# A change to a kernel

A Trainium2 kernel in raw Bass. Each change is traced through the code before it is run; then its result is given, and at the end why.

## The inputs

The reference program's inputs, by name, type and shape:

~~~text
x: float32 [16, 512, 512]
adj: float32 [16, 512, 512]
L0_gnn_router_w: float32 [512, 4]
L0_gnn_router_b: float32 [4]
L0_gnn_expert_w: float32 [4, 512, 512]
L0_gnn_bn_gamma: float32 [4, 512]
L0_gnn_bn_beta: float32 [4, 512]
L1_gnn_Wq: float32 [512, 512]
L1_gnn_Wk: float32 [512, 512]
L1_gnn_Wv: float32 [512, 512]
L1_gnn_Wo: float32 [512, 512]
~~~

## The kernel

This version passes the check below. Parts that the changes do not touch are left out, as marked.

~~~python
from contextlib import ExitStack
import concourse.bass as bass
from concourse import mybir
P = 128
ALU = mybir.AluOpType
ACT = mybir.ActivationFunctionType
AX = mybir.AxisListType
F32 = mybir.dt.float32
F32R = mybir.dt.float32r
U32 = mybir.dt.uint32
B, N, H = 16, 512, 512
NT = N // P
E = 4
HEADS, HD = 16, 32
G = HEADS // NT
J = 4
STEPS = G * NT
EPS = 1e-5
LOWEST = -3.0e38
QSCALE = float(H) ** -0.5 / 2.0
PARTS = ((0, 0), (0, 1), (1, 0))
SLOTS = ([("k", 2, 0)]
         + [("o", 0, -1), ("o", 1, -1), ("o", 2, -1), ("q", 2, 0), ("o", 3, -1), ("k", 3, 0), ("q", 3, 0)]
         + [("v", 0, 1), ("v", 1, 1), ("v", 2, 1), ("k", 0, 1), ("q", 0, 1), ("v", 3, 1), ("k", 1, 1), ("q", 1, 1)])
AHEAD = STEPS // 2
O_STEPS = {s: i for s, (kind, i, _) in enumerate(SLOTS) if kind == "o"}
O_ADDED = {s + 1: i for s, i in O_STEPS.items()}
O_NORMED = {s + 2: i for s, i in O_STEPS.items()}
X_LOADS = {2: 0, 4: 1, 5: 2, 6: 3}
Y_STEPS = {5: 0, 6: 1, 7: 2, 8: 3}
RELU_STEPS = {1: (0,), 2: (1, 2), 3: (3,)}
Y_NORMED = {s + 1: i for s, i in Y_STEPS.items()}
XT_EARLY, XT_MIDDLE = {8: 0, 9: 1}, {9: 2, 10: 3}
OT_STEPS = {0: 3, 6: 0, 8: 1, 12: 2}
ACT_COPIES_3 = (3, 4, 5, 6)
def copies_act(b, s, n=0):
    return (3 * STEPS + len(ACT_COPIES_3)) * b + 3 * s + sum(x < s for x in ACT_COPIES_3) + n
def copies_dve(b, s):
    return (STEPS - len(ACT_COPIES_3)) * b + s - sum(x < s for x in ACT_COPIES_3)
def x1_tile(b, t):
    return (NT * (2 * b - 2) + t) % (NT + 1)
def residual_tile(b, t):
    return (NT * (2 * b + 1) + t) % (NT + 1)
def need(eng, sem, count):
    if not isinstance(count, int) or count > 0:
        eng.wait_ge(sem, count)
def f32(ap):
    return ap.bitcast(F32)
def gnn_program(nc, x, adj, adj_t, router_wt, router_b, expert_w, bn_gamma, bn_beta, WqT, WkT, WvT, WoT, out):
    outT_dram = nc.dram_tensor("outT_spill", [B, H, N], F32).ap()
    x1_dram = nc.dram_tensor("x1_spill", [B, N, H], F32).ap()
    def rows(dram, b):
        return dram[bass.ds(b, 1)].rearrange("o (t p) n -> p (o t) n", p=P)
    def row_tile(dram, b, t):
        return dram[bass.ds(b, 1), t * P:(t + 1) * P, :].rearrange("o p n -> p (o n)")
    with ExitStack() as ctx:
        sems = {}
        def sem(name):
            sems[name] = ctx.enter_context(nc.semaphore(name))
            return sems[name]
        def sb(stack, name, shape, dt=F32):
            return stack.enter_context(nc.sbuf_tensor(name, shape, dt))
        bank = [ctx.enter_context(nc.psum_tensor(f"bank{i}", [P, 512], F32)) for i in range(8)]
        ident = sb(ctx, "ident", [P, P])
# ... lines 65 to 67 left out
        wT = {m: [sb(ctx, f"w{m}T{p}", [P, NT, H], F32R) for p in range(2)] for m in "kqvo"}
# ... lines 69 to 109 left out
            prob = sb(l1, "prob", [P, 2, J, N])
# ... lines 111 to 113 left out
            stage = {m: [sb(l1, f"stage_{m}{p}", [P, N], F32R) for p in range(2)] for m in "kq"}
# ... lines 115 to 175 left out
        xT_lo = sem("xT_lo")
        dense_ps = {m: sem(f"dense_ps_{m}") for m in "kqvo"}
        stage_hi = {m: sem(f"stage_hi_{m}") for m in "kq"}
        stage_lo = {m: sem(f"stage_lo_{m}") for m in "kq"}
        packed = {m: sem(f"packed_{m}") for m in "kq"}
        v_done = sem("v_done")
        s_ps = sem("s_ps")
        s_max = sem("s_max")
        neg_done = sem("neg_done")
        exp_done = sem("exp_done")
        p_ps = sem("p_ps")
# ... lines 187 to 194 left out
        r_sb = sem("r_sb")
        o_norm = sem("o_norm")
        oT_hi = sem("oT_hi")
        oT_lo = sem("oT_lo")
# ... lines 199 to 208 left out
        s_bank = (bank[0], bank[1], bank[2], bank[0])
        dense_bank = (bank[3], bank[7])
        t_bank, pv_bank = bank[4:6], bank[6]
        def by_block(ps):
            return ps[:, :].rearrange("p (h n) -> p h n", n=P)
        first_y_bank = (bank[3], bank[0], bank[1], bank[2])
        first_xT_bank = (bank[7], bank[4], bank[5], bank[6])
        last_o_bank = (dense_bank[0], dense_bank[1], s_bank[1], s_bank[2])
        y_bank = {t: dense_bank[(s + 1) % 2] for s, t in Y_STEPS.items()}
        xT_bank = {t: dense_bank[s % 2] for s, t in XT_EARLY.items()}
        xT_bank.update({t: dense_bank[(s + 1) % 2] for s, t in XT_MIDDLE.items()})
        def wait_apart(eng, sem, count):
            if isinstance(count, int):
                need(eng, sem, count)
            else:
                count = eng.to_reg(count)
                eng.wait_ge(ident_zero, 1)
                eng.wait_ge(sem, count)
        def layer0_over(eng):
            eng.wait_ge(outT_ps, NT * B)
            eng.wait_ge(outT_sb, NT * B)
            eng.wait_ge(outT_kept, B)
            eng.wait_ge(outT_spilled, 16 * B)
        def iterations(body):
            for b in range(B):
                body(b, b % 2, b == 0, b == B - 1)
        def is_live(slot, first, last):
            rel = SLOTS[slot][2]
            return not (rel < 0 and first) and not (rel > 0 and last)
        block = ctx.enter_context(nc.Block())
        @block.sync
        def _(sp):
            def load0(b):
                wait_apart(sp, x_lo, b)
                wait_apart(sp, x_added, 3 * b)
                sp.dma_start(x_raw[:, :, :], rows(x, b)).then_inc(x_in, 16)
                wait_apart(sp, adjT_lo, b)
                sp.dma_start(adj_raw[:, :, :], rows(adj_t, b)).then_inc(adj_in, 16)
            def spill_outT(b):
                wait_apart(sp, outT_sb, NT * b + NT)
                sp.dma_start(rows(outT_dram, b), outT[:, :, :]).then_inc(outT_spilled, 16)
# ... lines 250 to 265 left out
            def load_adj(b, t, reused):
                if reused:
                    wait_apart(sp, s_max, 64 * (b - 1) + J * (12 + t) + J)
                sp.dma_start(adj_sb[:, t, :], row_tile(adj, b, t)).then_inc(adj1_in[t], 16)
            def load_yT(b, par):
                wait_apart(sp, pv_ps, 8 * (b - 1))
                sp.dma_start(v[:, par, :, :], rows(outT_dram, b)).then_inc(yT_in, 16)
            def pack(m, b, g):
                ring = g % 2
                wait_apart(sp, s_ps, 64 * b + 16 * (g - 1))
                dst = kp if m == "k" else qp
                for half, split in ((0, stage_hi[m]), (1, stage_lo[m])):
                    wait_apart(sp, split, NT * b + g + 1)
                    for part in ((half, half + 2) if m == "k" else (2 * half, 2 * half + 1)):
                        sp.dma_start(f32(dst[part * HD:(part + 1) * HD, ring, :, :]).rearrange("p j n -> p (j n)"),
                                     f32(stage[m][half][:, :])).then_inc(packed[m], 16)
            def spill_x1(b):
                wait_apart(sp, x1_done, NT * b + NT)
                for t in range(NT):
                    sp.dma_start(row_tile(x1_dram, b, t), z[:, x1_tile(b, t), :]).then_inc(x1_spilled, 16)
            def load_x1(b, last):
                sp.wait_ge(x1_spilled, 64 * (b + 1 if last else b + 2))
                sp.wait_ge(xT_ps, NT * (b + 1 if last else b + 2))
                for t in range(NT):
                    if t == 0 or last:
                        need(sp, out_stored[NT - 1 if t == 0 else t - 1], 16 * b)
                    sp.dma_start(z[:, residual_tile(b, t), :], row_tile(x1_dram, b, t)).then_inc(x1_back, 16)
            layer0_over(sp)
# ... lines 294 to 301 left out
            def batch(b, par, first, last):
                if not last:
                    load_yT(b + 1, 1 - par)
                for s in range(STEPS):
                    kind, i, rel = SLOTS[s]
                    if kind in "kq" and is_live(s, first, last):
                        pack(kind, b + rel, i)
                    if s == 9 and not last:
                        spill_x1(b + 1)
                    if s >= 12 and not last:
                        load_adj(b + 1, s - 12, True)
                    if s == 13:
                        load_x1(b, last)
# ... lines 315 to 318 left out
        def _(pool):
            nc.gpsimd.memset(ident[:, :], 0.0).then_inc(ident_zero, 1)
            pool.wait_ge(ident_zero, 1)
            nc.gpsimd.affine_select(out=ident[:, :], in_=ident[:, :], compare_op=ALU.not_equal, fill=1.0,
                                    base=0, pattern=[[-1, P]], channel_multiplier=1).then_inc(consts_made, 1)
            nc.gpsimd.memset(minus_half[:, :], -0.5).then_inc(consts_made, 1)
# ... lines 325 to 337 left out
            def layer_norm_rstd(which, b, t, mv_sem, eps_sem, rstd_sem):
                wait_apart(pool, mv_sem, NT * b + t + 1)
                nc.gpsimd.tensor_scalar(veps[:, which, t % 2, :], mv_ln[:, which, t % 2, 1:2], EPS, None,
                                        ALU.add).then_inc(eps_sem, 1)
                pool.wait_ge(eps_sem, NT * b + t + 1)
                nc.gpsimd.tensor_tensor(rstd[:, which, t % 2, :], veps[:, which, t % 2, :],
                                        minus_half[:, 0:1], ALU.pow).then_inc(rstd_sem, 1)
            def softmax_weights(b, g):
                ring = g % 2
                n = 3 * (G * b + g)
                wait_apart(pool, exp_done, 64 * b + 16 * g + 16)
                nc.gpsimd.tensor_scalar(is_512[:, :], row_sum[:, ring, :], float(N), None,
                                        ALU.is_equal).then_inc(live_chain, 1)
# ... lines 351 to 362 left out
            def store_out(b, t):
                wait_apart(pool, f_done, NT * b + t + 1)
                pool.dma_start(row_tile(out, b, t), z[:, residual_tile(b, t), :]).then_inc(out_stored[t], 16)
            def load_x(b, t, first):
                if t == 0:
                    pool.wait_ge(x1_spilled, 64 * b)
                    pool.wait_ge(xT_ps, NT * b)
                else:
                    need(pool, out_stored[t - 1], 16 * (b - 1))
                pool.dma_start(z[:, x1_tile(b, t), :], row_tile(x, b, t)).then_inc(x1_x_in[t], 16)
# ... lines 373 to 377 left out
            def batch(b, par, first, last):
                for s in range(STEPS):
                    if s in X_LOADS and not last:
                        load_x(b + 1, X_LOADS[s], first)
                    if s % NT == 3:
                        softmax_weights(b, s // NT)
                    if s in O_ADDED and not first:
                        layer_norm_rstd(1, b - 1, O_ADDED[s], f_mv, f_eps, f_rstd)
                    if s in O_NORMED and not first:
                        store_out(b - 1, O_NORMED[s])
                    if s in Y_STEPS and not last:
                        layer_norm_rstd(0, b + 1, Y_STEPS[s], y_mv, y_eps, y_rstd)
# ... lines 390 to 392 left out
            for t in range(NT):
                store_out(B - 1, t)
        @block.tensor
        def _(pe):
            mm = nc.tensor.matmul
            def z_tiles(b):
                pe.wait_ge(x_lo, b + 1)
                pe.wait_ge(adjT_lo, b + 1)
                for i in range(NT):
                    if i == 1:
                        score_product(b)
                    for mt in range(NT):
                        for n, (a, c) in enumerate(PARTS):
                            ins = mm(z_bank[i][:, :], x_part[a][:, mt, i * P:(i + 1) * P], adjT[c][:, mt, :],
                                     start=(mt == 0 and n == 0), stop=(mt == NT - 1 and n == 2))
                    ins.then_inc(z_ps, 1)
            def out_tile(b, i):
                if i == 0:
                    pe.wait_ge(sel_lo, b + 1)
                if i < 2:
                    need(pe, outT_sb, NT * (b - 1) + 3 + i)
                else:
                    pe.wait_ge(outT_sb, NT * b + i - 1)
                ps = out_bank[i % 2]
                for ht in range(NT):
                    if i == 0:
                        pe.wait_ge(z_lo, NT * b + ht + 1)
                    for n, (a, c) in enumerate(PARTS):
                        ins = mm(ps[:, :], w_sel[a][:, ht, i * P:(i + 1) * P], zT[c][:, ht, :],
                                 start=(ht == 0 and n == 0), stop=(ht == NT - 1 and n == 2))
                ins.then_inc(outT_ps, 1)
            def score_product(b):
                pe.wait_ge(scored, E * b + E)
                need(pe, route, 5 * b)
                mm(score_bank[0:1, 0:E], inv_n[:, :], score_part[:, :], start=True, stop=True).then_inc(score_ps, 1)
            pe.wait_ge(consts_made, 5 + E)
            z_tiles(0)
            def batch0(b):
                for i in range(NT):
                    out_tile(b, i)
                z_tiles(b + 1)
# ... lines 434 to 437 left out
            pe.wait_ge(route, 5 * B)
            nc.tensor.transpose(onehot_bank[:, B * E:B * E + 2 * E * NT], gb_rows[:, :], ident[0:2 * E * NT, 0:2 * E * NT])
            mm(onehot_bank[:, 0:B * E], ones_row[:, :], onehot_row[:, :, :].rearrange("p b e -> p (b e)"),
               start=True, stop=True).then_inc(onehot_ps, 1)
            for i in range(NT):
                out_tile(B - 1, i)
            def y_rows(b, t, ps, par):
                pe.wait_ge(yT_relu, NT * b + NT)
                for kt in range(NT):
                    ins = nc.tensor.transpose(ps[:, kt * P:(kt + 1) * P],
                                              v[:, par, kt, t * P:(t + 1) * P], ident[:, :])
                ins.then_inc(y_ps, 1)
            def x1_transpose(b, t, ps):
                pe.wait_ge(x1_done, NT * b + t + 1)
                for ht in range(NT):
                    ins = nc.tensor.transpose(ps[:, ht * P:(ht + 1) * P],
                                              z[:, x1_tile(b, t), ht * P:(ht + 1) * P], ident[:, :])
                ins.then_inc(xT_ps, 1)
            def dense(kind, b, i, tiles, ps):
                if kind == "o" and i == 0:
                    pe.wait_ge(oT_lo, NT * b + tiles[-1] + 1)
                if kind == "v" and tiles[0] == 0:
                    pe.wait_ge(xT_lo, NT * b + i + 1)
                if kind == "k" and i == 0 and tiles[0] == 0:
                    pe.wait_ge(xT_lo, NT * b + NT)
                for t in tiles:
                    for n, (a, c) in enumerate(PARTS):
                        if kind in "kq":
                            w, m = wT[kind][a][:, t, i * P:(i + 1) * P], xT[c][:, t, :]
                        elif kind == "v":
                            w, m = xT[a][:, t, i * P:(i + 1) * P], wT["v"][c][:, t, :]
                        else:
                            w, m = oT[a][:, t, i * P:(i + 1) * P], wT["o"][c][:, t, :]
                        ins = mm(ps[:, :], w, m, start=(t == 0 and n == 0), stop=(t == NT - 1 and n == 2))
                if tiles[-1] == NT - 1:
                    ins.then_inc(dense_ps[kind], 1)
            def scores(b, s, heads):
                g, t = s // NT, s % NT
                if t == 0 and heads[0] == 0:
                    for m in "kq":
                        pe.wait_ge(packed[m], 64 * (NT * b + g + 1))
                if heads[0] == 0:
                    need(pe, s_max, 64 * b + J * s)
                else:
                    pe.wait_ge(s_max, 64 * b + J * s + 1)
                for j in heads:
                    mm(s_bank[j][:, :], qp[:, g % 2, j, t * P:(t + 1) * P], kp[:, g % 2, j, :],
                       start=True, stop=True).then_inc(s_ps, 1)
            def weigh_v(b, s, par):
                g, t = s // NT, s % NT
                if s == 1:
                    pe.wait_ge(v_done, NT * b + NT)
                if t == 1:
                    need(pe, o_norm, G * b + g)
                pe.wait_ge(pT_act, copies_act(b, s + 1))
                pe.wait_ge(pT_dve, copies_dve(b, s + 1))
                for mt in range(NT):
                    for j in range(J):
                        c = (g * J + j) * HD
                        ins = mm(pv_bank[j * HD:(j + 1) * HD, (t - 1) * P:(t + 1) * P], v[:, par, mt, c:c + HD],
                                 probT[:, j, mt, :], start=(mt == 0), stop=(mt == NT - 1), skip_group_check=True)
                ins.then_inc(pv_ps, 1)
            def spread_recip(b, g):
                pe.wait_ge(wide_done, G * b + g + 1)
                for t in range(NT):
                    ins = nc.tensor.transpose(t_bank[0][:, t * P:(t + 1) * P],
                                              recip_wide[:, J * t:J * t + J, :].rearrange("p a d -> p (a d)"),
                                              ident[:, :])
                ins.then_inc(r_ps, 1)
            def prob_transpose(b, s, j):
                pe.wait_ge(exp_done, 64 * b + J * s + j + 1)
                for mt in range(NT):
                    ins = nc.tensor.transpose(t_bank[j % 2][:, mt * P:(mt + 1) * P],
                                              prob[:, s % 2, j, mt * P:(mt + 1) * P], ident[:, :])
                ins.then_inc(p_ps, 1)
            def t_bank_freed(n, b, s):
                if n == 0 or (s - 1) % STEPS in ACT_COPIES_3:
                    need(pe, pT_act, copies_act(b, s))
                else:
                    need(pe, pT_dve, copies_dve(b, s))
            pe.wait_ge(w_lo, 4)
            for t in range(NT):
                y_rows(0, t, first_y_bank[t], 0)
            pe.wait_ge(outT_sb, NT * B)
            pe.wait_ge(bn_chain, BN_BANK)
            for t in range(2):
                x1_transpose(0, t, first_xT_bank[t])
            for s in range(AHEAD, STEPS):
                kind, i, _ = SLOTS[s]
                if s in (AHEAD + 1, AHEAD + 2):
                    x1_transpose(0, s - AHEAD + 1, first_xT_bank[s - AHEAD + 1])
                if s == AHEAD:
                    pe.wait_ge(y_sum, 1)
                elif s == AHEAD + 1:
                    pe.wait_ge(xT_lo, 1)
                else:
                    pe.wait_ge(freed[SLOTS[s - 2][0]], SLOTS[s - 2][1] + 1)
                dense(kind, 0, i, range(NT), dense_bank[s % 2])
            scores(0, 0, (0, 1, 2))
            scores(0, 0, (3,))
            def batch(b, par, first, last):
                reader = [(freed[SLOTS[s][0]], NT * b + SLOTS[s][1] + 1) for s in (STEPS - 2, STEPS - 1)]
                for s in range(STEPS):
                    kind, i, rel = SLOTS[s]
                    there = is_live(s, first, last)
                    other = (s + 1) % 2
                    group_end = s % NT == 0 and not (first and s == 0)
                    late = s in XT_EARLY
                    def next_scores(heads):
                        if s + 1 < STEPS:
                            scores(b, s + 1, heads)
                        elif not last:
                            scores(b + 1, 0, heads)
                    def dense_half(half):
                        if there:
                            if half == 0:
                                pe.wait_ge(*reader[s % 2])
                            dense(kind, b + rel, i, (2 * half, 2 * half + 1), dense_bank[s % 2])
                    next_scores((0, 1, 2))
                    if s in XT_EARLY and not last:
                        pe.wait_ge(*reader[s % 2])
                        x1_transpose(b + 1, XT_EARLY[s], dense_bank[s % 2])
                        reader[s % 2] = (xT_lo, NT * (b + 1) + XT_EARLY[s] + 1)
                    if not late:
                        dense_half(0)
                    if last and s == STEPS - 1:
                        dense("o", b, 1, range(NT - 1), last_o_bank[1])
                    if group_end:
                        t_bank_freed(0, b, s)
                        spread_recip(b if s else b - 1, s // NT - 1 if s else G - 1)
                    next_scores((3,))
                    if s > 0 and s % 2 == 0:
                        weigh_v(b, s - 1, par)
                    elif s == 0 and not first:
                        weigh_v(b - 1, STEPS - 1, 1 - par)
                    if group_end:
                        pe.wait_ge(r_sb, G * b + s // NT)
                    if not group_end:
                        t_bank_freed(0, b, s)
                    prob_transpose(b, s, 0)
                    t_bank_freed(1, b, s)
                    prob_transpose(b, s, 1)
                    if s in Y_STEPS and not last:
                        pe.wait_ge(*reader[other])
                        y_rows(b + 1, Y_STEPS[s], dense_bank[other], 1 - par)
                        reader[other] = (y_sum, NT * (b + 1) + Y_STEPS[s] + 1)
                    if s in XT_MIDDLE and not last:
                        pe.wait_ge(*reader[other])
                        x1_transpose(b + 1, XT_MIDDLE[s], dense_bank[other])
                        reader[other] = (xT_lo, NT * (b + 1) + XT_MIDDLE[s] + 1)
                    if not late:
                        dense_half(1)
                    if last and s == STEPS - 2:
                        for n in range(2):
                            pe.wait_ge(*reader[n])
                        dense("o", b, 0, range(NT - 1), last_o_bank[0])
                    if last and s == STEPS - 1:
                        pe.wait_ge(s_max, 64 * B)
                        dense("o", b, 2, range(NT - 1), last_o_bank[2])
                    pe.wait_ge(pT_act, copies_act(b, s, 1))
                    prob_transpose(b, s, 2)
                    pe.wait_ge(pT_act, copies_act(b, s, 2))
                    prob_transpose(b, s, 3)
                    if late:
                        dense_half(0)
                        dense_half(1)
                    if there:
                        reader[s % 2] = (freed[kind], NT * (b + rel) + i + 1)
            iterations(batch)
            pe.wait_ge(pT_act, copies_act(B, 0))
            spread_recip(B - 1, G - 1)
            weigh_v(B - 1, STEPS - 1, 1)
            dense("o", B - 1, 3, range(NT - 1), last_o_bank[3])
            for i in range(NT):
                dense("o", B - 1, i, (NT - 1,), last_o_bank[i])
        @block.scalar
        def _(act):
            def copy(dst, src, scale=1.0):
                return nc.scalar.activation(dst, src, ACT.Copy, scale=scale)
            def split_x(b):
                act.wait_ge(x_in, 16 * b + 16)
                need(act, z_ps, NT * b)
                copy(x_part[0][:, :, :], x_raw[:, :, :]).then_inc(x_hi, 1)
            def adjT_high(b):
                act.wait_ge(adj_in, 16 * b + 16)
                need(act, z_ps, NT * b)
                copy(adjT[0][:, :, :], adj_raw[:, :, :]).then_inc(adjT_hi, 1)
            def pick_expert(b):
                wait_apart(act, route, 5 * b + 4)
                no = act.value_load(index8[0:1, 0:1], min_val=0, max_val=E - 1)
                need(act, outT_ps, NT * b)
                copy(w_sel[0][:, :, :],
                     expert[:, bass.ds(no, 1), :, :].rearrange("p o t n -> p (o t) n")).then_inc(sel_hi, 1)
            def z_high(b, t):
                act.wait_ge(z_ps, NT * b + t + 1)
                need(act, outT_ps, NT * b)
                copy(zT[0][:, t, :], z_bank[t][:, :]).then_inc(z_hi, 1)
            def z_and_expert(b):
                z_high(b, 0)
                pick_expert(b)
                for t in range(1, NT):
                    z_high(b, t)
            def copy_outT(b, tiles=range(NT)):
                for t in tiles:
                    act.wait_ge(outT_ps, NT * b + t + 1)
                    if t == 0:
                        need(act, outT_spilled, 16 * b)
                        need(act, outT_st, NT * b)
                    copy(outT[:, t, :], out_bank[t % 2][:, :]).then_inc(outT_sb, 1)
            def weight_high(i):
                act.wait_ge(raw_in, 16 * i + 16)
                m = "kqvo"[i]
                copy(wT[m][0][:, :, :], w_raw[:, :, :], QSCALE if m == "q" else 1.0).then_inc(w_hi, 1)
            split_x(0)
            adjT_high(0)
# ... lines 653 to 658 left out
            def batch0(b):
                split_x(b + 1)
                adjT_high(b + 1)
                copy_outT(b)
                z_and_expert(b + 1)
# ... lines 664 to 671 left out
            def relu_yT(b, t, par):
                if t == 0:
                    act.wait_ge(yT_in, 16 * b + 16)
                nc.scalar.activation(v[:, par, t, :], v[:, par, t, :], ACT.Relu,
                                     bias=bn_bias[:, bass.ds(b, 1), t:t + 1].rearrange("p o c -> p (o c)"),
                                     scale=bn_scale[:, bass.ds(b, 1), t:t + 1].rearrange("p o c -> p (o c)")).then_inc(yT_relu, 1)
            def xT_high(b, t, ps):
                act.wait_ge(xT_ps, NT * b + t + 1)
                need(act, dense_ps["q"], NT * b)
                copy(xT[0][:, :, t * P:(t + 1) * P], by_block(ps)).then_inc(xT_hi, 1)
            def dense_out(s, b, par):
                kind, i, _ = SLOTS[s]
                ps = dense_bank[s % 2]
                act.wait_ge(dense_ps[kind], NT * b + i + 1)
                if kind == "v":
                    if i == 0:
                        act.wait_ge(y_ps, NT * b + NT)
                    copy(v[:, par, i, :], ps[:, :]).then_inc(v_done, 1)
                else:
                    need(act, packed[kind], 64 * (NT * b + i))
                    copy(stage[kind][0][:, :], ps[:, :]).then_inc(stage_hi[kind], 1)
            def exp(b, s, j):
                g, t = s // NT, s % NT
                if j == 0:
                    act.wait_ge(neg_done, 16 * b + s + 1)
                    if t == 0:
                        need(act, wide_done, G * b + g - 1)
                nc.scalar.activation(prob[:, s % 2, j, :], prob[:, s % 2, j, :], ACT.Exp, scale=2.0,
                                     bias=neg_max[:, s % 2, j:j + 1],
                                     accum_out=row_sum[:, g % 2, J * t + j:J * t + j + 1]).then_inc(exp_done, 1)
            def copy_probT(b, s, j):
                act.wait_ge(p_ps, 64 * b + J * s + j + 1)
                copy(probT[:, j, :, s % 2 * P:(s % 2 + 1) * P], by_block(t_bank[j % 2])).then_inc(pT_act, 1)
            def copy_recip(b, g):
                act.wait_ge(r_ps, G * b + g + 1)
                need(act, oT_lo, G * b + g)
                copy(recip[:, :], t_bank[0][:, :]).then_inc(r_sb, 1)
            def oT_high(b, g):
                act.wait_ge(o_norm, G * b + g + 1)
                if g == 0:
                    need(act, dense_ps["o"], NT * b)
                copy(oT[0][:, g, :], recip[:, :]).then_inc(oT_hi, 1)
            act.wait_ge(bn_ready, 1)
            for t in range(NT):
                relu_yT(0, t, 0)
            for t in range(NT):
                xT_high(0, t, first_xT_bank[t])
            for s in range(AHEAD, STEPS):
                dense_out(s, 0, 0)
            for j in range(J):
                exp(0, 0, j)
            def batch(b, par, first, last):
                for s in range(STEPS):
                    nb, ns = (b, s + 1) if s + 1 < STEPS else (b + 1, 0)
                    ahead = not (last and ns == 0)
                    group_end = s % NT == 0 and not (first and s == 0)
                    gb, gg = (b, s // NT - 1) if s > 0 else (b - 1, G - 1)
                    if group_end:
                        copy_recip(gb, gg)
                    if s in XT_EARLY and not last:
                        xT_high(b + 1, XT_EARLY[s], xT_bank[XT_EARLY[s]])
                    copy_probT(b, s, 0)
                    copy_probT(b, s, 1)
                    if s in OT_STEPS and not (first and s == 0):
                        oT_high(b if s else b - 1, OT_STEPS[s])
                    if s in XT_MIDDLE and not last:
                        xT_high(b + 1, XT_MIDDLE[s], xT_bank[XT_MIDDLE[s]])
                    if ahead:
                        exp(nb, ns, 0)
                        exp(nb, ns, 1)
                    copy_probT(b, s, 2)
                    if s in ACT_COPIES_3:
                        copy_probT(b, s, 3)
                    kind, i, rel = SLOTS[s]
                    if kind != "o" and is_live(s, first, last):
                        dense_out(s, b + rel, 1 - par)
                    if ahead:
                        exp(nb, ns, 2)
                        exp(nb, ns, 3)
                    if s in RELU_STEPS and not last:
                        for t in RELU_STEPS[s]:
                            relu_yT(b + 1, t, 1 - par)
# ... lines 754 to 757 left out
        def _(dve):
            tt = nc.vector.tensor_tensor
            def low(dst, ps, hi):
                return tt(dst, ps, f32(hi), ALU.subtract)
            def sum_x(b):
                dve.wait_ge(x_in, 16 * b + 16)
                tt(x_sum[:, :], x_raw[:, 0, :], x_raw[:, 1, :], ALU.add).then_inc(x_added, 1)
                for t in (2, 3):
                    dve.wait_ge(x_added, 3 * b + t - 1)
                    tt(x_sum[:, :], x_sum[:, :], x_raw[:, t, :], ALU.add).then_inc(x_added, 1)
            def adjT_low(b):
                need(dve, z_ps, NT * b)
                dve.wait_ge(adjT_hi, b + 1)
                tt(adjT[1][:, :, :], adj_raw[:, :, :], f32(adjT[0][:, :, :]), ALU.subtract).then_inc(adjT_lo, 1)
            def x_low(b):
                need(dve, z_ps, NT * b)
                dve.wait_ge(x_hi, b + 1)
                tt(x_part[1][:, :, :], x_raw[:, :, :], f32(x_part[0][:, :, :]), ALU.subtract).then_inc(x_lo, 1)
            def score(b):
                need(dve, score_ps, b)
                need(dve, route, 5 * b)
                wait_apart(dve, x_added, 3 * b + 3)
                for e in range(E):
                    wait_apart(dve, scored, E * b + e - 1)
                    nc.vector.tensor_tensor_reduce(product_bank[e % 2][:, :], x_sum[:, :], rw[:, e, :], 1.0, 0.0, ALU.mult, ALU.add,
                                                   score_part[:, e:e + 1]).then_inc(scored, 1)
# ... lines 784 to 798 left out
            def sel_low(b):
                wait_apart(dve, route, 5 * b + 4)
                no = dve.value_load(index8[0:1, 0:1], min_val=0, max_val=E - 1)
                dve.wait_ge(sel_hi, b + 1)
                tt(w_sel[1][:, :, :], expert[:, bass.ds(no, 1), :, :].rearrange("p o t n -> p (o t) n"),
                   f32(w_sel[0][:, :, :]), ALU.subtract).then_inc(sel_lo, 1)
            def z_low(b, tiles=range(NT)):
                need(dve, outT_ps, NT * b)
                for t in tiles:
                    dve.wait_ge(z_hi, NT * b + t + 1)
                    low(zT[1][:, t, :], z_bank[t][:, :], zT[0][:, t, :]).then_inc(z_lo, 1)
            def out_stats(b, t):
                dve.wait_ge(outT_sb, NT * b + t + 1)
                nc.vector.bn_stats(st_bn[:, t, :], outT[:, t, :]).then_inc(outT_st, 1)
                wait_apart(dve, outT_st, NT * b + t + 1)
                if t == 0:
                    wait_apart(dve, outT_kept, b)
                nc.vector.bn_aggr(mv_now[:, t, :], st_bn[:, t, :]).then_inc(outT_mv, 1)
            def keep_stats(b):
                dve.wait_ge(outT_mv, NT * b + NT)
                nc.vector.tensor_copy(mv[:, bass.ds(b, 1), :].rearrange("p o c -> p (o c)"),
                                      mv_now[:, :, :].rearrange("p t c -> p (t c)")).then_inc(outT_kept, 1)
# ... lines 821 to 847 left out
            def weight_low(i):
                m = "kqvo"[i]
                dve.wait_ge(w_hi, i + 1)
                if m == "q":
                    ins = nc.vector.scalar_tensor_tensor(out=wT[m][1][:, :, :], in0=w_raw[:, :, :], scalar=QSCALE,
                                                         in1=f32(wT[m][0][:, :, :]), op0=ALU.mult, op1=ALU.subtract)
                else:
                    ins = tt(wT[m][1][:, :, :], w_raw[:, :, :], f32(wT[m][0][:, :, :]), ALU.subtract)
                ins.then_inc(w_lo, 1)
            batch0(0)
            for b in range(1, 5):
# ... lines 859 to 862 left out
            chain = [0]
            def link(ins):
                chain[0] += 1
                ins.then_inc(bn_chain, 1)
                dve.wait_ge(bn_chain, chain[0])
            dve.wait_ge(onehot_ps, 1)
# ... lines 869 to 904 left out
                link(nc.vector.tensor_reduce(dst[:, :, :], prod_b, AX.X, ALU.add))
            dve.wait_ge(bn_chain, chain[0])
            nc.vector.memset(veps[:, :, :, :], 1.0).then_inc(bn_ready, 1)
            layer0_over(dve)
            def norm_stats(which, b, t, sum_sem, st_sem, mv_sem, rstd_sem):
                dve.wait_ge(sum_sem, NT * b + t + 1)
                tile = (residual_tile if which else x1_tile)(b, t)
                nc.vector.bn_stats(st_ln[:, which, t % 2, :], z[:, tile, :]).then_inc(st_sem, 1)
                wait_apart(dve, st_sem, NT * b + t + 1)
                nc.vector.bn_aggr(mv_ln[:, which, t % 2, :], st_ln[:, which, t % 2, :]).then_inc(mv_sem, 1)
            def normalise(which, b, t, rstd_sem, done_sem):
                dve.wait_ge(rstd_sem, NT * b + t + 1)
                tile = (residual_tile if which else x1_tile)(b, t)
                nc.vector.tensor_scalar(z[:, tile, :], z[:, tile, :], mv_ln[:, which, t % 2, 0:1],
                                        rstd[:, which, t % 2, 0:1], ALU.subtract, ALU.mult).then_inc(done_sem, 1)
            def add_y(b, t, ps):
                dve.wait_ge(x1_x_in[t], 16 * b + 16)
                dve.wait_ge(y_ps, NT * b + t + 1)
                tile = x1_tile(b, t)
                tt(z[:, tile, :], ps[:, :], z[:, tile, :], ALU.add).then_inc(y_sum, 1)
            def x1_stats(b, t):
                norm_stats(0, b, t, y_sum, y_st, y_mv, y_rstd)
            def x1_norm(b, t):
                normalise(0, b, t, y_rstd, x1_done)
            def xT_low(b, t, ps):
                dve.wait_ge(xT_hi, NT * b + t + 1)
                low(xT[1][:, :, t * P:(t + 1) * P], by_block(ps),
                    xT[0][:, :, t * P:(t + 1) * P]).then_inc(xT_lo, 1)
            def stage_low(s, b):
                kind, i, _ = SLOTS[s]
                dve.wait_ge(stage_hi[kind], NT * b + i + 1)
                low(stage[kind][1][:, :], dense_bank[s % 2][:, :], stage[kind][0][:, :]).then_inc(stage_lo[kind], 1)
            def bias_and_max(b, s, heads):
                g, t = s // NT, s % NT
                if heads[0] == 0:
                    dve.wait_ge(adj1_in[t], 16 * b + 16)
                    need(dve, p_ps, 64 * b + J * (s - 1))
                    if t == 0:
                        need(dve, live_chain, 3 * (G * b + g - 1))
                for j in heads:
                    wait_apart(dve, s_ps, 64 * b + J * s + j + 1)
                    nc.vector.tensor_tensor_reduce(prob[:, s % 2, j, :], s_bank[j][:, :], adj_sb[:, t, :], 1.0, LOWEST,
                                                   ALU.add, ALU.max,
                                                   row_max[:, g % 2, J * t + j:J * t + j + 1]).then_inc(s_max, 1)
            def negate_max(b, s):
                g, t = s // NT, s % NT
                dve.wait_ge(s_max, 64 * b + J * s + J)
                need(dve, exp_done, 64 * b + J * (s - 1))
                nc.vector.tensor_scalar(neg_max[:, s % 2, :], row_max[:, g % 2, J * t:J * t + J], -2.0, None,
                                        ALU.mult).then_inc(neg_done, 1)
            def copy_probT(b, s, j):
                dve.wait_ge(p_ps, 64 * b + J * s + j + 1)
                nc.vector.tensor_copy(probT[:, j, :, s % 2 * P:(s % 2 + 1) * P],
                                      by_block(t_bank[j % 2])).then_inc(pT_dve, 1)
            def inverse_sum(b, g):
                dve.wait_ge(exp_done, 64 * b + 16 * g + 16)
                need(dve, wide_done, G * b + g)
                nc.vector.reciprocal(inv_sum[:, :], row_sum[:, g % 2, :]).then_inc(inv_half, 1)
                dve.wait_ge(live_chain, 3 * (G * b + g) + 3)
                dve.wait_ge(inv_half, G * b + g + 1)
                nc.vector.tensor_tensor(zeros_inv[:, :], live[:, :], inv_sum[:, :], ALU.mult).then_inc(inv_done, 1)
            def weigh(b, g):
                dve.wait_ge(r_sb, G * b + g + 1)
                dve.wait_ge(pv_ps, 8 * b + 2 * g + 2)
                tt(recip[:, :], pv_bank[:, :], recip[:, :], ALU.mult).then_inc(o_norm, 1)
            def oT_low(b, g):
                dve.wait_ge(oT_hi, G * b + g + 1)
                low(oT[1][:, g, :], recip[:, :], oT[0][:, g, :]).then_inc(oT_lo, 1)
            def add_residual(b, t, ps):
                dve.wait_ge(x1_back, 64 * b + 64)
                dve.wait_ge(dense_ps["o"], NT * b + t + 1)
                tile = residual_tile(b, t)
                tt(z[:, tile, :], ps[:, :], z[:, tile, :], ALU.add).then_inc(f_sum, 1)
            def out_stats1(b, t):
                norm_stats(1, b, t, f_sum, f_st, f_mv, f_rstd)
            def out_norm(b, t):
                normalise(1, b, t, f_rstd, f_done)
# ... lines 982 to 989 left out
            for t in (NT - 2, NT - 1):
                xT_low(0, t, first_xT_bank[t])
            for s in range(AHEAD, STEPS):
                if SLOTS[s][0] != "v":
                    stage_low(s, 0)
# ... lines 995 to 997 left out
            def batch(b, par, first, last):
                for s in range(STEPS):
                    nb, ns = (b, s + 1) if s + 1 < STEPS else (b + 1, 0)
                    ahead = not (last and ns == 0)
                    group_end = s % NT == 0 and not (first and s == 0)
                    gb, gg = (b, s // NT - 1) if s > 0 else (b - 1, G - 1)
                    if ahead:
                        bias_and_max(nb, ns, (0,))
                    if s > 0 and s - 1 not in ACT_COPIES_3:
                        copy_probT(b, s - 1, 3)
                    elif s == 0 and not first:
                        copy_probT(b - 1, STEPS - 1, 3)
                    if ahead:
                        bias_and_max(nb, ns, (1, 2))
                    if s > 0:
                        (kind, i, rel), there = SLOTS[s - 1], is_live(s - 1, first, last)
                    else:
                        (kind, i, _), rel, there = SLOTS[STEPS - 1], 0, not first
                    if kind in "kq" and there:
                        stage_low((s - 1) % STEPS, b + rel)
                    if ahead:
                        bias_and_max(nb, ns, (3,))
                        negate_max(nb, ns)
                    if s in XT_EARLY and not last:
                        xT_low(b + 1, XT_EARLY[s], xT_bank[XT_EARLY[s]])
                    if kind == "o" and there:
                        add_residual(b - 1, i, dense_bank[(s - 1) % 2])
                        out_stats1(b - 1, i)
                    if s in O_NORMED and not first:
                        out_norm(b - 1, O_NORMED[s])
                    if s in Y_NORMED and not last:
                        x1_norm(b + 1, Y_NORMED[s])
                    if s % NT == 3:
                        inverse_sum(b, s // NT)
                    if s > 1 and s - 1 in OT_STEPS:
                        oT_low(b, OT_STEPS[s - 1])
                    if group_end:
                        weigh(gb, gg)
                    if s == 0 and not first:
                        oT_low(b - 1, OT_STEPS[s])
                    if s in Y_STEPS and not last:
                        add_y(b + 1, Y_STEPS[s], y_bank[Y_STEPS[s]])
                        x1_stats(b + 1, Y_STEPS[s])
                    if s in XT_MIDDLE and not last:
                        xT_low(b + 1, XT_MIDDLE[s], xT_bank[XT_MIDDLE[s]])
            iterations(batch)
            copy_probT(B - 1, STEPS - 1, 3)
            weigh(B - 1, G - 1)
            oT_low(B - 1, G - 1)
# ... lines 1047 to 1052 left out
BN_VAR = 16
BN_BANK = 2
_INS = ["x", "adj", "L0_gnn_router_w", "L0_gnn_router_b", "L0_gnn_expert_w", "L0_gnn_bn_gamma", "L0_gnn_bn_beta",
        "L1_gnn_Wq", "L1_gnn_Wk", "L1_gnn_Wv", "L1_gnn_Wo"]
_LAID = _INS[:2] + ["adj_t"] + _INS[2:]
def kernel(**inputs):
# ... lines 1059 to 1071 left out
    for name in _LAID:
        a = _np.ascontiguousarray(given[name])
        arrays[f"in_{name}_dram"] = a
        args.append(nc.dram_tensor(f"in_{name}_dram", a.shape, _mybir.dt.from_np(a.dtype), kind="ExternalInput").ap())
    args.append(nc.dram_tensor("out_0_dram", (B, N, H), _mybir.dt.from_np(_np.dtype("float32")),
# ... lines 1077 to 1081 left out
~~~

## The check

Each version is built for the chip and then run in the instruction-level simulator with its race detector on. The run must end, and the outputs must be finite and agree with the reference within bounds. A version can fail by a data race, a semaphore race, a deadlock, NaN or inf, wrong values, a read of memory that it has not written, or a refusal by the build. The simulator fills memory that was never written with NaN and refuses most reads of bytes that still belong to an earlier tile. The race detector takes semaphore waits and drains, with what follows from them, as order. Queue order serves between TensorE's matmuls and transposes, except in the row-tile case below; on another engine it does not order a compute instruction's write after an earlier compute instruction's read, whatever the distance. It also counts as data races, when nothing orders them, two engines on one PSUM bank and 32-partition quadrant, reads included; two matmuls from different row tiles of one tiling mode into one bank and quadrant; and two Pool instructions in which different Q7 cores both read or both write the same 16 partitions, the cores being counted from each operand's start partition. A wait on an engine's compute instruction covers its earlier compute instructions. Most reads of SBUF or PSUM bytes last written under another tensor's name are refused, padding included.

## Change 1, to the kernel above

~~~diff
--- before.py
+++ after.py
@@ -471,16 +471,33 @@
                         ins = mm(ps[:, :], w, m, start=(t == 0 and n == 0), stop=(t == NT - 1 and n == 2))
                 if tiles[-1] == NT - 1:
                     ins.then_inc(dense_ps[kind], 1)
+            def dense_product(kind, b, i, n, ps):
+                t, (a, c) = n // 3, PARTS[n % 3]
+                if kind == "o" and i == 0 and n % 3 == 0:
+                    pe.wait_ge(oT_lo, NT * b + t + 1)
+                if kind == "v" and n == 0:
+                    pe.wait_ge(xT_lo, NT * b + i + 1)
+                if kind == "k" and i == 0 and n == 0:
+                    pe.wait_ge(xT_lo, NT * b + NT)
+                if kind in "kq":
+                    w, m = wT[kind][a][:, t, i * P:(i + 1) * P], xT[c][:, t, :]
+                elif kind == "v":
+                    w, m = xT[a][:, t, i * P:(i + 1) * P], wT["v"][c][:, t, :]
+                else:
+                    w, m = oT[a][:, t, i * P:(i + 1) * P], wT["o"][c][:, t, :]
+                ins = mm(ps[:, :], w, m, start=(n == 0), stop=(n == 3 * NT - 1))
+                if n == 3 * NT - 1:
+                    ins.then_inc(dense_ps[kind], 1)
             def scores(b, s, heads):
                 g, t = s // NT, s % NT
                 if t == 0 and heads[0] == 0:
                     for m in "kq":
                         pe.wait_ge(packed[m], 64 * (NT * b + g + 1))
-                if heads[0] == 0:
-                    need(pe, s_max, 64 * b + J * s)
-                else:
-                    pe.wait_ge(s_max, 64 * b + J * s + 1)
                 for j in heads:
+                    if j == 3:
+                        pe.wait_ge(s_max, 64 * b + J * s + 1)
+                    else:
+                        need(pe, s_max, 64 * b + (J * s if j == 0 else J * (s - 1) + j + 1))
                     mm(s_bank[j][:, :], qp[:, g % 2, j, t * P:(t + 1) * P], kp[:, g % 2, j, :],
                        start=True, stop=True).then_inc(s_ps, 1)
             def weigh_v(b, s, par):
@@ -504,12 +521,13 @@
                                               recip_wide[:, J * t:J * t + J, :].rearrange("p a d -> p (a d)"),
                                               ident[:, :])
                 ins.then_inc(r_ps, 1)
-            def prob_transpose(b, s, j):
-                pe.wait_ge(exp_done, 64 * b + J * s + j + 1)
-                for mt in range(NT):
-                    ins = nc.tensor.transpose(t_bank[j % 2][:, mt * P:(mt + 1) * P],
-                                              prob[:, s % 2, j, mt * P:(mt + 1) * P], ident[:, :])
-                ins.then_inc(p_ps, 1)
+            def prob_block(b, s, j, mt):
+                if mt == 0:
+                    pe.wait_ge(exp_done, 64 * b + J * s + j + 1)
+                ins = nc.tensor.transpose(t_bank[j % 2][:, mt * P:(mt + 1) * P],
+                                          prob[:, s % 2, j, mt * P:(mt + 1) * P], ident[:, :])
+                if mt == NT - 1:
+                    ins.then_inc(p_ps, 1)
             def t_bank_freed(n, b, s):
                 if n == 0 or (s - 1) % STEPS in ACT_COPIES_3:
                     need(pe, pT_act, copies_act(b, s))
@@ -535,6 +553,7 @@
                 dense(kind, 0, i, range(NT), dense_bank[s % 2])
             scores(0, 0, (0, 1, 2))
             scores(0, 0, (3,))
+            scores(0, 1, (0, 1, 2))
             def batch(b, par, first, last):
                 reader = [(freed[SLOTS[s][0]], NT * b + SLOTS[s][1] + 1) for s in (STEPS - 2, STEPS - 1)]
                 for s in range(STEPS):
@@ -542,41 +561,59 @@
                     there = is_live(s, first, last)
                     other = (s + 1) % 2
                     group_end = s % NT == 0 and not (first and s == 0)
-                    late = s in XT_EARLY
-                    def next_scores(heads):
-                        if s + 1 < STEPS:
-                            scores(b, s + 1, heads)
+                    late = s in XT_EARLY and not last
+                    def next_score(j, ahead):
+                        if s + ahead < STEPS:
+                            scores(b, s + ahead, (j,))
                         elif not last:
-                            scores(b + 1, 0, heads)
-                    def dense_half(half):
+                            scores(b + 1, s + ahead - STEPS, (j,))
+                    def project(first_product, count):
                         if there:
-                            if half == 0:
+                            if first_product == 0:
                                 pe.wait_ge(*reader[s % 2])
-                            dense(kind, b + rel, i, (2 * half, 2 * half + 1), dense_bank[s % 2])
-                    next_scores((0, 1, 2))
-                    if s in XT_EARLY and not last:
+                            for n in range(first_product, first_product + count):
+                                dense_product(kind, b + rel, i, n, dense_bank[s % 2])
+                    def transpose_and_project(j, first_product):
+                        for mt in range(NT):
+                            prob_block(b, s, j, mt)
+                            project(first_product + mt, 1)
+                    def transpose_alone(j):
+                        for mt in range(NT):
+                            prob_block(b, s, j, mt)
+                    if late:
                         pe.wait_ge(*reader[s % 2])
                         x1_transpose(b + 1, XT_EARLY[s], dense_bank[s % 2])
                         reader[s % 2] = (xT_lo, NT * (b + 1) + XT_EARLY[s] + 1)
-                    if not late:
-                        dense_half(0)
+                    even = s % 2 == 0
+                    t_bank_freed(0, b, s)
+                    if group_end:
+                        spread_recip(b if s else b - 1, s // NT - 1 if s else G - 1)
+                    if even and not late:
+                        project(0, 4)
                     if last and s == STEPS - 1:
                         dense("o", b, 1, range(NT - 1), last_o_bank[1])
-                    if group_end:
-                        t_bank_freed(0, b, s)
-                        spread_recip(b if s else b - 1, s // NT - 1 if s else G - 1)
-                    next_scores((3,))
-                    if s > 0 and s % 2 == 0:
+                    if even or late:
+                        next_score(3, 1)
+                    if s > 0 and even:
                         weigh_v(b, s - 1, par)
                     elif s == 0 and not first:
                         weigh_v(b - 1, STEPS - 1, 1 - par)
                     if group_end:
                         pe.wait_ge(r_sb, G * b + s // NT)
-                    if not group_end:
-                        t_bank_freed(0, b, s)
-                    prob_transpose(b, s, 0)
+                    if late:
+                        transpose_alone(0)
+                    elif even:
+                        transpose_and_project(0, 4)
+                    else:
+                        transpose_and_project(0, 0)
+                        next_score(3, 1)
                     t_bank_freed(1, b, s)
-                    prob_transpose(b, s, 1)
+                    if late:
+                        transpose_alone(1)
+                    elif even:
+                        transpose_and_project(1, 8)
+                    else:
+                        transpose_and_project(1, 4)
                     if s in Y_STEPS and not last:
                         pe.wait_ge(*reader[other])
                         y_rows(b + 1, Y_STEPS[s], dense_bank[other], 1 - par)
@@ -585,8 +622,6 @@
                         pe.wait_ge(*reader[other])
                         x1_transpose(b + 1, XT_MIDDLE[s], dense_bank[other])
                         reader[other] = (xT_lo, NT * (b + 1) + XT_MIDDLE[s] + 1)
-                    if not late:
-                        dense_half(1)
                     if last and s == STEPS - 2:
                         for n in range(2):
                             pe.wait_ge(*reader[n])
@@ -595,12 +630,18 @@
                         pe.wait_ge(s_max, 64 * B)
                         dense("o", b, 2, range(NT - 1), last_o_bank[2])
                     pe.wait_ge(pT_act, copies_act(b, s, 1))
-                    prob_transpose(b, s, 2)
+                    if late:
+                        transpose_and_project(2, 0)
+                        project(4, 8)
+                    elif even:
+                        transpose_alone(2)
+                    else:
+                        transpose_and_project(2, 8)
                     pe.wait_ge(pT_act, copies_act(b, s, 2))
-                    prob_transpose(b, s, 3)
-                    if late:
-                        dense_half(0)
-                        dense_half(1)
+                    for mt in range(NT):
+                        prob_block(b, s, 3, mt)
+                        if mt < J - 1:
+                            next_score(mt, 2)
                     if there:
                         reader[s % 2] = (freed[kind], NT * (b + rel) + i + 1)
             iterations(batch)
@@ -938,10 +979,10 @@
                 g, t = s // NT, s % NT
                 if heads[0] == 0:
                     dve.wait_ge(adj1_in[t], 16 * b + 16)
-                    need(dve, p_ps, 64 * b + J * (s - 1))
                     if t == 0:
                         need(dve, live_chain, 3 * (G * b + g - 1))
                 for j in heads:
+                    need(dve, p_ps, 64 * b + J * (s - 2) + j + 1)
                     wait_apart(dve, s_ps, 64 * b + J * s + j + 1)
                     nc.vector.tensor_tensor_reduce(prob[:, s % 2, j, :], s_bank[j][:, :], adj_sb[:, t, :], 1.0, LOWEST,
                                                    ALU.add, ALU.max,
~~~

### Trace

1. Hunks in order:
   - `dense_product` is new. It issues one of the 12 products of a projection, with waits on `oT_lo` and `xT_lo` and an increment of `dense_ps`.
   - `scores` now waits per head on `s_max`, for banks 0, 1, 2, 0.
   - `prob_block` replaces `prob_transpose`, one block at a time, into `t_bank[j % 2]`.
   - The PE prologue adds `scores(0, 1, (0, 1, 2))`.
   - The PE batch issues heads 0 to 2 of step s+2 at the end of step s, and head 3 of s+1 inside step s. Projections are mixed with transposes, and `t_bank_freed(0, ...)` moves up.
   - DVE `bias_and_max` waits on `p_ps` per head, at `J * (s - 2) + j + 1`.

2. Do the products add up to 12 with one start and one stop?
   - Even: `project(0, 4)`, then 4..7 with head 0 and 8..11 with head 1.
   - Odd: 0..3, 4..7 and 8..11 with heads 0, 1, 2.
   - Late (8, 9, not last): `transpose_and_project(2, 0)` gives 0..3 and `project(4, 8)` gives 4..11.
   - In the last batch, slots 8 and 9 have rel 1 and are not live, so nothing is issued.
   - Start is n==0 and stop is n==11. `t, (a, c) = n // 3, PARTS[n % 3]` repeats the old order. Only the call with first product 0 waits for `reader[s % 2]`, and it is always the first. The interleaved transposes go to banks 4 and 5 or the other dense bank, so no `start` clears an open group's bits.

3. Are the operand waits kept? "o" with i==0 waits `NT * b + t + 1` at n = 0, 3, 6, 9, one tile each. Slot 1 reaches tile 3 at n=9 and needs `oT_low(b - 1, 3)`, which DVE issues in its step 0. "v" waits at n==0 and "k" 0 waits for all four `xT_lo` at n==0. Later i follow on the same in-order PE queue.

4. Is each score bank free? Bank 0 for head 0 of step s was last read for head 3 of s-1, count J*s. Bank 1 was last read for head 1 of s-1, count J*(s-1)+2, and bank 2 gives J*(s-1)+3. Head 3 needs head 0 of the same step, J*s+1. The code waits exactly these. For (b+1, 0) they become 64(b+1), 64(b+1)-2 and 64(b+1)-1, also right. PSUM collisions on banks 0 to 2 are closed by these lines.

5. Is `s_ps` still incremented in the order DVE counts? Prologue: (0, heads 0..3), (1, heads 0..2). Step 0 gives (1, 3) then (2, 0..2); step 1 gives (2, 3) then (3, 0..2). Step 14 gives (15, 3) and (b+1, 0, heads 0..2); step 15 gives (b+1, 0, 3) and (b+1, 1, 0..2). In the last batch step 14 issues only (15, 3) and step 15 none. Late steps issue head 3 through `if even or late`. Sequential, none lost or doubled.

6. Is the weaker `p_ps` wait enough for `prob`? DVE writes `prob[:, s % 2, j, :]`, last read by the transposes of step s-2 head j. The completion count is 64b + J*(s-2) + j + 1, the wait exactly. At s=0 of b=1 it is 57+j, step 14 of batch 0. The transpose itself waited for `exp_done`, so the ACT write is ordered too. `row_max` keeps its `live_chain` wait, and its earlier negate is eight steps old, ordered through `neg_done`, `exp_done` and `p_ps`.

7. Can the end-of-step wait lock? At the end of step s, PE waits `s_max` >= J*(s+2), with head 3 of step s half transposed.
   - DVE must reach `bias_and_max(nb, ns, (3,))` in its step s. Before it come head 0 of s+1 (issued at the end of s-1), `copy_probT(b, s - 1, 3)` and `stage_low` of slot s-1, which needs ACT `dense_out` of step s-1.
   - Its `p_ps` waits name step s-1 only. None needs `p_ps` of (s, 3).
   - ACT in steps 3 to 6 does wait for (s, 3), before `dense_out(s)` where there is one, the exps of heads 2 and 3 of s+1 and, in step 3, a relu; DVE needs none of these in its step s. No cycle.

8. Do the packed operands arrive when group starts are asked for one step sooner? Requests come at the ends of steps 2, 6, 10, 14.
   - Step 2: q1 from slot 15 is staged low in DVE step 0. The SP waits before its pack include `s_max` through step 14 of the previous batch.
   - Step 6: q2, slot 4, DVE step 5. Step 10: q3, slot 7, DVE step 8; pack k3 waits `s_ps` 64b+32, scores through step 7, already issued.
   - Step 14: q0, slot 12, DVE step 13; the pack waits 64b+48, step 11. SP runs it before `load_adj`.
   - Ring overwrite: pack still waits for all 16 scores of group g-2, and the counts stay in order, so reads are finished.

9. Odd steps place `next_score(3, 1)` after the reader wait. Could that reader need DVE beyond head 3 of s+1? Step 1: stage of q1, DVE step 0. Step 5: `f_sum` from step 4. Step 7: `y_sum` from step 6. Step 11: `xT_lo` from the end of step 10. Step 13: DVE step 12. Step 15: ACT step 13. All belong to earlier steps, and those steps need only PE work through the same number. The late readers are met before or in step s: at step 8 `xT_low` follows head 3 of step 9, which PE issues before its head 2 wait.

10. Transposes: head 0 waits for all ACT copies through s-1, including head 2 in `t_bank[0]`. Head 1 waits for head 3's copy. Heads 2 and 3 wait for copies 1 and 2 of this step. `spread_recip` follows `t_bank_freed(0, ...)`, and `r_sb` is awaited before head 0. `weigh_v` still precedes the first block, so `p_ps` protects `probT`: TensorE matmuls complete in program order, as the Trainium skill's TensorE page states. `t_bank_freed(1, ...)` needs DVE only past head 0 of s+1.

11. Prologue: the added scores wait `s_max` 4, 2, 3. The DVE lines for `bias_and_max(0, 0, ...)` are partly left out; the former first action of step 0 waited for the same count 4 with nothing new from PE before it. The tail is consistent too: `last_o_bank[2]` is bank 1 and waits for `s_max` 64B, and bank 2 follows on the same queue.

12. No printed line gives a race, a wrong count or a cycle. The riskiest access is DVE's write to `prob` with scores two steps ahead, closed by `need(dve, p_ps, 64 * b + J * (s - 2) + j + 1)`. The next is the `s_max` wait inside head 3's transposes, closed by DVE's order in step s. The forecast is a pass, with remaining risk in unseen lines.

Verdict before the run: it passes the check (chance of passing: 88 in 100).

### Result

The version passed the check. It also gave the right result on a Trainium2 chip.

## Why change 1 passed

A near version deadlocked:

~~~text
DeadlockException: Deadlock detected!
simulate(): machine quiescent with 28 timeline(s) still parked — deadlock:
  core 0 I-1407: parked on SemWait { wait: SyncWait { sync_type: semaphore, id: 172, ant_name: Some("exp_done"), wait_mode: sem_ge_imm, wait_value: Some(16), wait_reg: None }, receive_overhead_ns: 35 }
  core 0 I-146: parked on SemWait { wait: SyncWait { sync_type: semaphore, id: 169, ant_name: Some("s_ps"), wait_mode: sem_ge_imm, wait_value: Some(16), wait_reg: None }, receive_overhead_ns: 0 }
[cut]
~~~

From that version to this one (the hunks that bear on the fault; 2 others are left out):

~~~diff
--- before.py
+++ after.py
@@ -494,9 +494,9 @@
                     for m in "kq":
                         pe.wait_ge(packed[m], 64 * (NT * b + g + 1))
-                if heads[0] == 0:
-                    need(pe, s_max, 64 * b + J * s)
-                else:
-                    pe.wait_ge(s_max, 64 * b + J * s + 1)
                 for j in heads:
+                    if j == 3:
+                        pe.wait_ge(s_max, 64 * b + J * s + 1)
+                    else:
+                        need(pe, s_max, 64 * b + (J * s if j == 0 else J * (s - 1) + j + 1))
                     mm(s_bank[j][:, :], qp[:, g % 2, j, t * P:(t + 1) * P], kp[:, g % 2, j, :],
                        start=True, stop=True).then_inc(s_ps, 1)
@@ -979,8 +980,8 @@
                 if heads[0] == 0:
                     dve.wait_ge(adj1_in[t], 16 * b + 16)
-                    need(dve, p_ps, 64 * b + J * (s - 1))
                     if t == 0:
                         need(dve, live_chain, 3 * (G * b + g - 1))
                 for j in heads:
+                    need(dve, p_ps, 64 * b + J * (s - 2) + j + 1)
                     wait_apart(dve, s_ps, 64 * b + J * s + j + 1)
                     nc.vector.tensor_tensor_reduce(prob[:, s % 2, j, :], s_bank[j][:, :], adj_sb[:, t, :], 1.0, LOWEST,
~~~

The riskiest spot is the end of each PE step: scores for step s+2 are issued between the transposes of step s, head 3. The code decides it: a wait there may need only work that does not depend on that head finishing.

The near version kept `pe.wait_ge(s_max, 64 * b + J * s + 1)` for every call whose first head is not 0. In batch 0, step 0, its `next_score(1, 2)` waited for `s_max` 9, the reduction of (2, 0). DVE's `need(dve, p_ps, 64 * b + J * (s - 1))` held that reduction until `p_ps` 4. PE had reached only 3, since head 3 was unfinished: a cycle.

Now head 1 waits for 6, its own bank's last reader, and DVE waits for `p_ps` 1 before (2, 0). By the code, either new line alone opens this step 0 cycle; neither alone was run.

The message does not print this pair. The parked `exp_done` 16 and `s_ps` 16 waits are likely Pool's `softmax_weights(0, 0)` and SP's `pack` of k group 2, both downstream. The near version also put `weigh_v` after head 0's transposes, which leaves its `probT` reads unordered with ACT's next copy; no run shows that.

The trace in hindsight. The forecast was right. Steps 4, 6 and 7 decided it: exact per-head bank counts, the per-head `p_ps` count, and DVE step s needing no `p_ps` of (s, 3). Step 7 is false in "head 3 of step s half transposed": at the `s_max` wait for J*(s+2), only block 0 of four has been issued. Its conclusion stands, since `p_ps` rises only after the last block. Step 11 rested partly on left-out DVE lines for `bias_and_max(0, 0, ...)`; the pass settles in the simulator that the prologue waits are met, and the run on the chip gave the right result too. The other printed counts, including 57+j, 64b+32 and 64b+48, recount correctly.

To carry over. When scores are issued ahead from inside an unfinished transpose group, work out every producer count per head and check that neither the PE wait nor the DVE wait behind it needs that group's own completion increment.
